# A change to a kernel

A Trainium2 kernel in raw Bass for eight cores. Each change is traced through the code before it is run; then its result is given, and at the end why.

## The inputs

From the reference program:

~~~python
kernel_name = 'mk_adaln_d1_jaxref_2048_075c8a'
~~~

The reference program's inputs, by name, type and shape, before any split over the cores:

~~~text
L0_attn_x: float32 [4, 2048, 2048]
L0_attn_wq: float32 [2048, 2048]
L0_attn_wk: float32 [2048, 2048]
L0_attn_wv: float32 [2048, 2048]
L0_attn_wo: float32 [2048, 2048]
L0_ffn_w1: float32 [8192, 2048]
L0_ffn_w2: float32 [8192, 2048]
L0_ffn_w3: float32 [2048, 8192]
L0_c: float32 [4, 2048]
L0_wmod: float32 [2048, 12288]
~~~

## The kernel

This version passes the check below. Parts that the changes do not touch are left out, as marked.

~~~python
import math
from contextlib import ExitStack
import numpy as np
import concourse.bass as bass
import concourse.mybir as mybir
from concourse.bass_utils import run_bass_kernel_spmd
F32 = mybir.dt.float32
BF16 = mybir.dt.bfloat16
AF = mybir.ActivationFunctionType
ALU = mybir.AluOpType
AX = mybir.AxisListType
B, T, D, NH, HD = 4, 2048, 2048, 16, 128
DFF = 8192
NKC = D // 128
NFC = DFF // 128
OWN = 1024
NTT = OWN // 128
SCALE_S = 1.0 / math.sqrt(HD)
MAGIC = 12582912.0
MODV = (2, 4, 3, 5)
# ... lines 21 to 28 left out
NU = NH * NTT
def unit_items(u):
    h, i = u // 8, u % 8
    if h < 12:
        g = h // 4 + 1
        p = [("K", h + 1, t) for t in range(4)] + [("Q", h + 1, t) for t in range(2)]
        p += [("V", g, 4 * (h % 4) + t) for t in range(4)]
        place = {0: (0, 1), 1: (2, "a"), 2: (3, "m0"), 3: (4, "a"),
                 4: (5, 6), 5: (7, "a"), 6: (8, "m1"), 7: (9, "a")}[i]
    elif h < 15:
        p = [("K", h + 1, t) for t in range(4)] + [("Q", h + 1, t) for t in range(2)]
        place = {0: (0, None), 1: (1, "a"), 2: (2, "m0"), 3: (None, "a"),
                 4: (3, None), 5: (4, "a"), 6: (5, "m1"), 7: (None, "a")}[i]
    else:
        p = []
        place = {0: (None, None), 1: (None, "a"), 2: ("m0", None), 3: (None, "a"),
                 4: (None, None), 5: (None, "a"), 6: ("m1", None), 7: (None, "a")}[i]
    out = []
    for w in place:
        if w is None or (w == "a" and u < 3):
            out.append(None)
        elif w == "a":
            out.append(("AV", (u - 3) // 2, 0))
        elif w == "m0" or w == "m1":
            out.append(("M", 2 * h + (w == "m1"), 0))
        else:
            out.append(p[w])
    return out
# ... lines 57 to 86 left out
ABS_AT = [range(9 * u // 4, min(256, 9 * (u + 1) // 4)) for u in range(NU)]
ON_DVE = [n % 9 in (1, 4, 7) for n in range(256)]
ABS_CNT = [sum(1 for m in range(n + 1) if ON_DVE[m] == ON_DVE[n]) for n in range(256)]
NABS_D = sum(ON_DVE)
NABS = 256 - NABS_D
def build(nc):
# ... lines 93 to 101 left out
    w1_d = nc.dram_tensor("w1", [NFC, 128, NKC * 128], F32, kind="ExternalInput").ap()
    w2_d = nc.dram_tensor("w2", [NFC, 128, NKC * 128], F32, kind="ExternalInput").ap()
# ... lines 104 to 107 left out
    row_d = nc.dram_tensor("modrow", [4, D], F32, kind="Internal").ap()
# ... lines 109 to 113 left out
    def sb(name, shape, dtype, kb):
        return nc.alloc_sbuf_tensor_at(name, shape, dtype, offset=base + int(kb * 1024)).ap()
# ... lines 116 to 124 left out
    cst = sb("cst", [128, 4], F32, 4.09375)
    st = sb("st", [128, 24], F32, 4.125)
    mv = sb("mv", [128, 4], F32, 4.25)
# ... lines 128 to 131 left out
    rws = sb("rws", [128, 4], F32, 4.40625)
    tk = sb("tk", [128, 16], F32, 4.4375)
# ... lines 134 to 138 left out
    qsb = sb("qsb", [128, 2 * OWN], BF16, 77)
# ... lines 140 to 163 left out
    ysb = sb("ysb", [128, NH * OWN], BF16, 5)
    wob = [sb("wo0", [128, NKC * 512], BF16, 113), sb("wo1", [128, NKC * 512], BF16, 81),
           sb("wo2", [128, NKC * 512], BF16, 37), sb("wo3", [128, NKC * 512], BF16, 53)]
    xres = sb("xres", [128, 2 * 2048], F32, 97)
    atmp = sb("atmp", [128, 1024], F32, 129)
    h2b = [sb("h2a", [128, 2048], F32, 181), sb("h2b", [128, 2048], F32, 69)]
    qtb = [sb("qta", [128, 2048], BF16, 77), sb("qtb", [128, 2048], BF16, 197)]
    gab = sb("gab", [128, 2048], F32, 189)
    cbb = sb("cbb", [128, 2048], F32, 165)
    sbb = sb("sbb", [128, 2048], F32, 173)
# ... lines 174 to 179 stand in the diff
    du1 = sb("du1", [128, 1024], F32, 201)
    mxb = sb("mxb", [128, 1024], BF16, 205)
    dgb = sb("dgb", [128, 1024], F32, 157)
    sbc = sb("sbc", [128, 1024], F32, 133)
    qt3 = [sb("qt3%d" % i, [128, 1024], F32, kb) for i, kb in enumerate((137, 153, 141, 181))]
    gbb = sb("gbb", [128, 2048], F32, 145)
# ... lines 186 to 190 left out
    PA = nc.alloc_psum_tensor("PA", [128, 2048], F32).ap()
    PB = nc.alloc_psum_tensor("PB", [128, 1024], F32).ap()
    PC = nc.alloc_psum_tensor("PC", [128, 1024], F32).ap()
    stack = ExitStack()
    def sem(name):
        return stack.enter_context(nc.semaphore(name))
    def sems(name, n):
        return [sem("%s%d" % (name, i)) for i in range(n)]
    ld_small, x_ld, mod_ld = sem("ld_small"), sems("x_ld", 4), sems("mod_ld", 4)
    wv_ld, wr_ld, abs_ld = sem("wv_ld"), sems("wr_ld", 5), sems("abs_ld", 4)
    wo_ld, row_st, y_st, y_ld = sems("wo_ld", 4), sem("row_st"), sems("y_st", 2), sem("y_ld")
# ... lines 202 to 214 stand in the diff
    v_bd, v_qt, v_q3, v_acc, v_out = sem("v_bd"), sem("v_qt"), sem("v_q3"), sem("v_acc"), sem("v_out")
    a_m3, a_q3 = sem("a_m3"), sem("a_q3")
    a_rope, a_silu, a_std, a_ln, a_exp = (
        sem("a_rope"), sem("a_silu"), sem("a_std"), sem("a_ln"), sem("a_exp"))
    a_abs, a_std2, a_qs, a_sq2 = sem("a_abs"), sem("a_std2"), sem("a_qs"), sem("a_sq2")
    a_rt, a_qm, a_q12, a_mg, a_su, a_sqh, a_bd = (
        sem("a_rt"), sem("a_qm"), sem("a_q12"), sem("a_mg"), sem("a_su"), sem("a_sqh"), sem("a_bd"))
    p_sq, p_init = sem("p_sq"), sem("p_init")
    pe_mod, pe_ln, pe_g, pe_s, pe_t = (
        sem("pe_mod"), sem("pe_ln"), sem("pe_g"), sem("pe_s"), sem("pe_t"))
    pe_ws, pe_wo, pe_qt, pe_du, pe_f, pe_bd = (
        sem("pe_ws"), sem("pe_wo"), sem("pe_qt"), sem("pe_du"), sem("pe_f"), sem("pe_bd"))
    pe_f2, pe_acc = sem("pe_f2"), sem("pe_acc")
    def part(t, i, n):
        return t[:, i * n:(i + 1) * n]
# ... lines 230 to 234 left out
    q123 = q12.rearrange("p (k s) -> p k s", k=NKC)
    U1 = [PA[:, 0:1024], PB[:, :]]
    U2 = [PA[:, 1024:2048], PC[:, :]]
    ACC = [part(PA, i, 512) for i in range(4)] + [part(PB, i, 512) for i in range(2)] + G
    w1f = w1_d.rearrange("a p n -> (a p n)")
    w2f = w2_d.rearrange("a p n -> (a p n)")
# ... lines 241 to 246 left out
        for it in items:
            n = INDEX[it]
            need[n % 2] = max(need[n % 2], FREED[n])
        return need
    def chunk(n):
# ... lines 252 to 258 stand in the diff
        e.dma_start(out=idf[:, :], in_=eye_d[:, :]).then_inc(ld_small, 16)
        for half in range(2):
            e.dma_start(out=rp[half][:, :], in_=pos_d[0:1, half * 1024:(half + 1) * 1024].broadcast_to(
                (64, 1024))).then_inc(ld_small, 16)
        for t in range(4):
# ... lines 264 to 277 left out
        for u in range(NU):
            for n in ABS_AT[u]:
                if n + 4 < 256:
                    e.wait_ge(v_abs if ON_DVE[n] else a_abs, ABS_CNT[n])
# ... lines 282 to 294 left out
            if u == 122:
                e.wait_ge(v_norm, 121)
                e.wait_ge(row_st, 64 * 3)
                e.dma_start(out=gab[:, :],
                            in_=row_d[0:1, :].broadcast_to((128, D))).then_inc(ga_ld, 16)
            if u in (118, 120, 124):
# ... lines 301 to 304 left out
                e.dma_start(out=ysb[:, h0 * OWN:h1 * OWN].rearrange("p (h t) -> p h t", h=h1 - h0),
                            in_=y_d[h0:h1, :, :].rearrange("h p t -> p h t")).then_inc(y_ld, 16)
        e.wait_ge(pe_g, DONE[("AV", 63, 0)])
        e.dma_start(out=part(xres, 0, 2048), in_=x_d[0:128, :]).then_inc(xr_ld[0], 16)
        e.wait_ge(a_abs, NABS)
        e.wait_ge(v_abs, NABS_D)
        e.dma_start(out=cbb[:, :], in_=row_d[1:2, :].broadcast_to((128, D))).then_inc(cs_ld, 16)
# ... lines 312 to 344 stand in the diff
        for tau in range(128):
            load_tile(tau)
        def load_x2(m):
            dgq, tt = m // 8, m % 8
            e.dma_start(out=xo[tt][:, :],
# ... lines 350 to 356 left out
        for j in range(64):
            load_tile(128 + j)
            if j == 4:
                e.wait_ge(pe_f, 256)
                e.wait_ge(row_st, 64 * 4)
                e.dma_start(out=gbb[:, :],
                            in_=row_d[3:4, :].broadcast_to((128, D))).then_inc(gb_ld, 16)
# ... lines 364 to 374 left out
        for tt in range(8):
            store_out(24 + tt)
        for tt in range(8):
            e.wait_ge(out_st[tt], 16 * 4)
    def gpsimd_program(e):
# ... lines 380 to 384 left out
        def load_piece(n):
# ... lines 386 to 388 left out
            if kind == "m":
                v, kc = MODV[i // 16] - 2, i % 16
                src = wmr_d[kc * 128:(kc + 1) * 128, v * D:(v + 1) * D]
# ... lines 392 to 404 left out
        def rotate(kind, h, t):
# ... lines 406 to 409 left out
            dst = part(ksb, h % 2, T) if kind == "K" else part(qsb, h % 2, OWN)
# ... lines 411 to 413 left out
            e.tensor_tensor(out=rt2[0:32, :], in0=src[32:64, :], in1=sinT[32:64, cs],
                            op=ALU.mult).then_inc(p_rot)
            e.tensor_tensor(out=rt2[32:64, :], in0=src[0:32, :], in1=sinT[0:32, cs],
                            op=ALU.mult).then_inc(p_rot)
            e.wait_ge(p_rot, 3 * m + 2)
            e.tensor_tensor(out=src[0:64, :], in0=src[0:64, :], in1=cosT[:, cs],
                            op=ALU.mult).then_inc(p_rot)
            e.tensor_copy(out=dst[64:128, cs], in_=src[64:128, :])
            e.wait_ge(p_rot, 3 * m + 3)
            e.tensor_tensor(out=dst[0:64, cs], in0=src[0:64, :], in1=rt2[:, :],
                            op=ALU.add).then_inc(p_kq)
# ... lines 425 to 452 left out
        e.wait_ge(a_qs, NTT)
        e.memset(sqacc[:, :], 0.0).then_inc(p_init)
        e.wait_ge(p_init, 1)
        for f in range(NFC):
# ... lines 457 to 459 left out
            e.tensor_tensor(out=sqacc[:, :], in0=sqacc[:, :], in1=ubuf[:, :],
                            op=ALU.add).then_inc(p_sq)
    def vector_program(e):
# ... lines 463 to 472 left out
        e.tensor_tensor(out=hl2[:, :, 1], in0=cvec[:, NKC:2 * NKC], in1=hl2[:, :, 0],
                        op=ALU.subtract).then_inc(v_hl)
# ... lines 475 to 479 left out
        for q in range(4):
# ... lines 481 to 486 left out
            e.tensor_scalar(out=rn[:, :], in0=ra[:, :], scalar1=R2PI, scalar2=MAGIC,
                            op0=ALU.mult, op1=ALU.add).then_inc(v_rope)
# ... lines 489 to 493 left out
            e.scalar_tensor_tensor(out=rr[:, :], in0=rn[:, :], scalar=-CW1, in1=ra[:, :],
                                   op0=ALU.mult, op1=ALU.add).then_inc(v_rope)
            for i, cw in enumerate((CW2, CW3)):
                e.wait_ge(v_rope, n + 4 + i)
                e.scalar_tensor_tensor(out=rr[:, :], in0=rn[:, :], scalar=-cw, in1=rr[:, :],
                                       op0=ALU.mult, op1=ALU.add).then_inc(v_rope)
# ... lines 500 to 504 left out
            else:
                e.tensor_scalar(out=ra[:, :], in0=rr[:, :], scalar1=-PI_F, scalar2=CW1,
                                op0=ALU.is_lt, op1=ALU.mult).then_inc(v_rope)
                e.wait_ge(v_rope, n + 7)
                e.tensor_tensor(out=rr[:, :], in0=rr[:, :], in1=ra[:, :], op=ALU.add).then_inc(v_rope)
            e.wait_ge(v_rope, n + 8)
            e.tensor_scalar(out=ra[:, :], in0=rr[:, :], scalar1=PI_F, scalar2=-CW1,
                            op0=ALU.is_gt, op1=ALU.mult).then_inc(v_rope)
            e.wait_ge(v_rope, n + 9)
            e.tensor_tensor(out=rr[:, :], in0=rr[:, :], in1=ra[:, :], op=ALU.add).then_inc(v_rope)
# ... lines 515 to 517 left out
        def ln_evict(m):
            tg, kp = m // 8, m % 8
            e.wait_ge(pe_ln, m + 1)
            for kc in (2 * kp, 2 * kp + 1):
                e.tensor_scalar(out=h_sb[:, kc * T + tg * 512:kc * T + (tg + 1) * 512],
                                in0=part(LNB[m % 6], kc % 2, 512), scalar1=modc[:, kc:kc + 1],
                                scalar2=modc[:, 16 + kc:17 + kc], op0=ALU.mult,
                                op1=ALU.add).then_inc(v_ln)
# ... lines 526 to 534 left out
        def ln_means(tg):
# ... lines 536 to 539 left out
            for q in range(4):
                e.bn_aggr(out=mv4[:, 2 * q:2 * q + 2], in_=part(st4, q, 24)).then_inc(v_ag)
        def ln_scales(tg):
# ... lines 543 to 547 left out
            e.scalar_tensor_tensor(out=ln4[:, 8:12], in0=mv4.rearrange("p (q t) -> p q t", t=2)[:, :, 0],
                                   scalar=-1.0, in1=ln4[:, 4:8], op0=ALU.mult,
                                   op1=ALU.mult).then_inc(v_rs)
            e.wait_ge(v_rs, 2 * tg + 2)
        def ln_apply(t):
# ... lines 553 to 555 left out
            e.tensor_scalar(out=xh[t % 6], in0=part(xrg, q, 2048), scalar1=ln4[:, 4 + q:5 + q],
                            scalar2=ln4[:, 8 + q:9 + q], op0=ALU.mult, op1=ALU.add).then_inc(v_xh)
# ... lines 558 to 566 left out
        e.tensor_reduce(out=modc[:, :], in_=G[0][:, 0:64].rearrange("p (n t) -> p n t", t=2),
                        axis=AX.X, op=ALU.add).then_inc(v_ca)
# ... lines 569 to 578 left out
        def add_row(i):
# ... lines 580 to 588 left out
            e.tensor_tensor(out=modacc[:, :], in0=G[n % 2], in1=modacc[:, :],
                            op=ALU.add).then_inc(g_free[n % 2])
            if i % 8 == 7:
                e.wait_ge(g_free[n % 2], FREED[n])
                if v == 0 or v == 3:
                    ng = 4 if v else 0
                    e.tensor_scalar(out=modt[:, :], in0=modacc[:, :], scalar1=0.0, scalar2=2.0,
                                    op0=ALU.is_ge, op1=ALU.mult).then_inc(v_gate)
# ... lines 597 to 599 left out
                    e.tensor_tensor(out=modacc[:, :], in0=modacc[:, :], in1=modt[:, :],
                                    op=ALU.mult).then_inc(v_gate)
# ... lines 602 to 605 left out
                    e.tensor_tensor(out=modacc[:, :], in0=modacc[:, :], in1=modt[:, :],
                                    op=ALU.mult).then_inc(v_row)
# ... lines 608 to 613 left out
        def copy_t(u):
            for hf in range(2):
                e.wait_ge(pe_t, 2 * u + hf + 1)
                e.tensor_copy(out=ptr4[:, 8 * hf:8 * hf + 8, u % 4 * 128:(u % 4 + 1) * 128],
                              in_=TB[hf].rearrange("p (k s) -> p k s", k=8)).then_inc(v_tc)
        def abs_sum(n):
            e.wait_ge(abs_ld[n % 4], 16 * (n // 4 + 1))
            e.tensor_reduce(out=accw[:, n:n + 1], in_=part(absr, n % 4, 1024), axis=AX.X,
                            op=ALU.add, apply_absolute_value=True).then_inc(v_abs)
        for u in range(NU):
            e.wait_ge(pe_s, u + 1)
            e.tensor_reduce(out=nm[:, u % 4:u % 4 + 1], in_=PA[:, :], axis=AX.X, op=ALU.max,
                            negate=True).then_inc(v_max)
            e.wait_ge(v_max, u + 1)
            e.tensor_scalar_mul(out=nm[:, 4 + u % 4:5 + u % 4], in0=nm[:, u % 4:u % 4 + 1],
# ... lines 629 to 646 stand in the diff
        e.tensor_reduce(out=wss[:, 0:2], in_=accw[:, 0:256].rearrange("p (w n) -> p w n", w=2),
                        axis=AX.X, op=ALU.add).then_inc(v_ws)
        def residual(tt, c):
            xt = part(xres, tt % 2, 2048)
            if c == 0:
                e.wait_ge(xr_ld[tt % 2], 16 * (tt // 2 + 1))
            e.wait_ge(pe_wo, 4 * tt + 2 * c + 2)
            if tt or c:
                e.wait_ge(v_x2, 2 * tt + c)
            e.tensor_tensor(out=atmp[:, :], in0=part(PA, c, 1024), in1=part(gab, c, 1024),
                            op=ALU.mult).then_inc(v_ev)
# ... lines 658 to 682 stand in the diff
            e.wait_ge(v_h2, 2 * tt + 1)
            e.scalar_tensor_tensor(out=h2, in0=h2, scalar=mv[:, 3:4], in1=sbb[:, :],
                                   op0=ALU.mult, op1=ALU.add).then_inc(v_h2)
            e.wait_ge(v_h2, 2 * tt + 2)
            if tt:
                e.wait_ge(v_tk, 6 * tt)
            e.tensor_reduce(out=tk[:, 1:2], in_=h2, axis=AX.X, op=ALU.max,
                            apply_absolute_value=True).then_inc(v_mx2)
        def token_scale(tt):
            n = 6 * tt
            if tt == 0:
                e.wait_ge(pe_ws, 1)
                e.tensor_scalar(out=wsm[:, 0:2], in0=G[0][:, 0:2], scalar1=1.0 / (DFF * D),
                                scalar2=1e-5, op0=ALU.mult, op1=ALU.max).then_inc(v_ws)
                e.wait_ge(v_ws, 2)
                e.reciprocal(out=rws[:, 0:2], in_=wsm[:, 0:2]).then_inc(v_ws)
            e.wait_ge(a_rt, tt + 1)
            e.reciprocal(out=tk[:, 3:4], in_=tk[:, 2:3]).then_inc(v_tk)
            e.wait_ge(v_mx2, tt + 1)
            e.wait_ge(v_tk, n + 1)
            e.tensor_scalar(out=tk[:, 4:5], in0=tk[:, 1:2], scalar1=tk[:, 3:4], scalar2=1e-5,
                            op0=ALU.mult, op1=ALU.max).then_inc(v_tk)
            e.wait_ge(v_tk, n + 2)
            e.reciprocal(out=tk[:, 5:6], in_=tk[:, 4:5]).then_inc(v_tk)
# ... lines 707 to 709 left out
            e.tensor_scalar(out=tk[:, 6:7], in0=tk[:, 5:6], scalar1=tk[:, 3:4], scalar2=127.0,
                            op0=ALU.mult, op1=ALU.mult).then_inc(v_tk)
            e.tensor_scalar(out=d1c[:, tt:tt + 1], in0=tk[:, 4:5], scalar1=wsm[:, 0:1],
                            scalar2=1.0 / 127.0, op0=ALU.mult, op1=ALU.mult).then_inc(v_tk)
            e.tensor_scalar(out=d2c[:, tt:tt + 1], in0=tk[:, 4:5], scalar1=wsm[:, 1:2],
                            scalar2=1.0 / 127.0, op0=ALU.mult, op1=ALU.mult).then_inc(v_tk)
# ... lines 716 to 718 left out
            e.tensor_scalar_mul(out=dg1[tt % 2][:, :], in0=idf[:, :],
                                scalar1=d1c[:, tt:tt + 1]).then_inc(v_dg)
        def put_du(tt):
            e.wait_ge(pe_du, tt + 1)
            e.tensor_copy(out=part(du1, tt, 128), in_=G[1][:, 0:128]).then_inc(v_du)
        e.wait_ge(ga_ld, 16)
# ... lines 725 to 738 stand in the diff
            elif tau >= 131 and tau % 16 == 2:
                e.wait_ge(pe_acc, 8 * ((tau - 131) // 16 + 1))
            elif tau >= 131:
                e.wait_ge(pe_f2, 15 * ((tau - 131) // 16) + (tau - 131) % 16 + 1)
# ... lines 743 to 749 stand in the diff
            e.tensor_scalar_min(out=tn, in0=tn, scalar1=1.0).then_inc(v_tern)
        def gate_mult(f):
            e.wait_ge(pe_f, 4 * f + 4)
            e.wait_ge(a_su, f + 1)
            e.tensor_tensor(out=part(hff, f, OWN), in0=ubuf[:, :], in1=U2[f % 2],
                            op=ALU.mult).then_inc(v_h)
            e.wait_ge(v_h, f + 1)
            if f:
                e.wait_ge(v_mx, 2 * f)
                e.tensor_tensor(out=mxb[:, :], in0=mxb[:, :], in1=part(hff, f, OWN),
                                op=ALU.max).then_inc(v_mx)
            else:
                e.tensor_copy(out=mxb[:, :], in_=part(hff, 0, OWN)).then_inc(v_mx)
# ... lines 763 to 772 stand in the diff
                gate_mult(f - 1)
            if f == NFC - 1:
                e.wait_ge(a_abs, NABS + 128)
                e.tensor_reduce(out=wss[:, 2:3], in_=accw[:, 256:384], axis=AX.X,
                                op=ALU.add).then_inc(v_ws)
                e.wait_ge(pe_ws, 2)
                e.tensor_scalar(out=wsm[:, 2:3], in0=PA[:, 0:1], scalar1=1.0 / (DFF * D),
                                scalar2=1e-5, op0=ALU.mult, op1=ALU.max).then_inc(v_ws)
                e.wait_ge(v_ws, 5)
                e.reciprocal(out=rws[:, 2:3], in_=wsm[:, 2:3]).then_inc(v_ws)
            if f < NFC - 1:
                make_tern(2 * f + 2)
            e.wait_ge(pe_f, 4 * f + 2)
            if f:
                e.wait_ge(p_sq, f)
            e.tensor_tensor(out=ubuf[:, :], in0=U1[f % 2], in1=du1[:, :],
                            op=ALU.mult).then_inc(v_u1)
            make_tern(2 * f + 3 if f < NFC - 1 else 128)
        gate_mult(NFC - 1)
        e.wait_ge(pe_bd, 1)
        e.tensor_reduce(out=mxt, in_=PA[:, 0:512].bitcast(BF16).rearrange("p (t n) -> p t n", t=8),
                        axis=AX.X, op=ALU.max, apply_absolute_value=True).then_inc(v_bd)
        e.wait_ge(v_bd, 1)
        e.tensor_tensor(out=mxt, in0=mxt, in1=d2c[:, :], op=ALU.mult).then_inc(v_bd)
# ... lines 797 to 801 left out
        e.scalar_tensor_tensor(out=s3, in0=ainv, scalar=127.0, in1=d2c[:, :], op0=ALU.mult,
                               op1=ALU.mult).then_inc(v_bd)
        e.wait_ge(v_bd, 5)
        e.tensor_tensor(out=dgb.rearrange("p (t n) -> p t n", t=8),
                        in0=idf.unsqueeze(1).broadcast_to((128, 8, 128)),
                        in1=s3.unsqueeze(2).broadcast_to((128, 8, 128)), op=ALU.mult).then_inc(v_bd)
        make_tern(129)
# ... lines 809 to 811 left out
        def quant3(k3):
            if k3 == 3:
                e.wait_ge(pe_bd, 3)
            elif k3 % 2 and k3 >= 4:
                e.wait_ge(a_q3, k3 // 2 - 1)
            e.tensor_tensor(out=qt3[k3 % 4][:, :], in0=part(hff, k3, OWN), in1=sbc[:, :],
                            op=ALU.mult).then_inc(v_qt)
            if k3 % 2 == 0:
                e.wait_ge(v_qt, k3 + 1)
                e.tensor_scalar(out=part(hff, k3, OWN), in0=qt3[k3 % 4][:, :], scalar1=MAGIC,
                                scalar2=MAGIC, op0=ALU.add, op1=ALU.subtract).then_inc(v_q3)
        def out_scale():
            e.tensor_tensor(out=dd, in0=d2c[:, :], in1=d2c[:, :], op=ALU.mult).then_inc(v_bd)
            e.wait_ge(pe_bd, 3)
            e.wait_ge(v_bd, 8)
            e.scalar_tensor_tensor(out=ms, in0=PB[:, 0:8], scalar=1.0 / DFF, in1=dd, op0=ALU.mult,
                                   op1=ALU.mult).then_inc(v_bd)
        def out_scale2():
# ... lines 830 to 832 left out
            e.tensor_tensor(out=m3, in0=mxt, in1=rs3, op=ALU.mult).then_inc(v_bd)
            e.wait_ge(v_bd, 11)
            e.tensor_scalar(out=m3, in0=m3, scalar1=1e-5, scalar2=1.0 / 127.0, op0=ALU.max,
                            op1=ALU.mult).then_inc(v_bd)
# ... lines 837 to 840 left out
        def finish(m):
# ... lines 842 to 845 left out
            e.scalar_tensor_tensor(out=part(etmp, m % 2, 512), in0=ACC[tt], scalar=m3[:, tt:tt + 1],
                                   in1=part(gbb, dgq, 512), op0=ALU.mult,
                                   op1=ALU.mult).then_inc(v_acc)
            e.wait_ge(x2_ld[tt], 16 * (dgq + 1))
            e.wait_ge(v_acc, m + 1)
            e.tensor_tensor(out=xo[tt][:, :], in0=xo[tt][:, :], in1=part(etmp, m % 2, 512),
                            op=ALU.add).then_inc(v_out)
# ... lines 853 to 865 left out
    def scalar_program(e):
# ... lines 867 to 870 left out
        for j in range(2):
            e.activation(out=tab[:, 5 + 2 * j:6 + 2 * j], in_=tab[:, j:j + 1], func=AF.Identity,
                         scale=tab[:, 4:5]).then_inc(a_rope)
        e.wait_ge(a_rope, 3)
        e.activation(out=tab[:, 6:7], in_=tab[:, 5:6], func=AF.Exp, scale=-1.0 / 64.0).then_inc(a_rope)
        e.activation(out=tab[:, 7:8], in_=tab[:, 7:8], func=AF.Exp, scale=-1.0 / 64.0).then_inc(a_rope)
        e.wait_ge(a_rope, 5)
        e.activation(out=tab[:, 7:8], in_=tab[:, 7:8], func=AF.Identity,
                     scale=tab[:, 2:3]).then_inc(a_rope)
# ... lines 880 to 884 left out
        def ln_std(tg):
# ... lines 886 to 888 left out
            e.activation(out=ln4[:, 0:4], in_=mv4.rearrange("p (q t) -> p q t", t=2)[:, :, 1],
                         func=AF.Sqrt, bias=cst[:, 0:1]).then_inc(a_std)
        def ln_evict(m):
            tg, kp = m // 8, m % 8
            e.wait_ge(pe_ln, m + 1)
            for kc in (2 * kp, 2 * kp + 1):
                e.activation(out=h_sb[:, kc * T + tg * 512:kc * T + (tg + 1) * 512],
                             in_=part(LNB[m % 6], kc % 2, 512), func=AF.Identity,
                             scale=modc[:, kc:kc + 1], bias=modc[:, 16 + kc:17 + kc]).then_inc(a_ln)
        def evict(it):
# ... lines 899 to 903 left out
            if it[0] in "KQ":
# ... lines 905 to 907 left out
                e.activation(out=raw[m % 2][:, :], in_=ps[:, :],
                             func=AF.Identity).then_inc(g_free[n % 2])
            elif it[0] == "V":
                _, g, t = it
                e.activation(out=part(part(vsb, g % 2, NKC * 512), t, 512), in_=ps[:, :],
                             func=AF.Identity).then_inc(g_free[n % 2])
            else:
# ... lines 915 to 919 left out
                else:
                    dst = part(part(ysb, 15, OWN), p - 60, 256)
                e.activation(out=dst, in_=ps[:, 0:256], func=AF.Identity).then_inc(g_free[n % 2])
# ... lines 923 to 937 left out
        def abs_sum(n, buf, ld, cnt):
            e.wait_ge(ld, cnt)
            e.activation(out=buf, in_=buf, func=AF.Abs, accum_out=accw[:, n:n + 1]).then_inc(a_abs)
        for u in range(NU):
            if u:
                evict(unit_items(u - 1)[1])
# ... lines 944 to 946 left out
            e.activation(out=part(pex, u % 2, 2048), in_=PA[:, :], func=AF.Exp,
                         bias=nm[:, 4 + u % 4:5 + u % 4], scale=SCALE_S,
                         accum_out=lsum[:, u % 4:u % 4 + 1]).then_inc(a_exp)
            evict(unit_items(u)[0])
            for n in ABS_AT[u]:
                if not ON_DVE[n]:
# ... lines 953 to 958 stand in the diff
                e.wait_ge(pe_qt, 2 * tt - 2)
            e.activation(out=qtb[tt % 2][:, :], in_=h2b[tt % 2][:, :], func=AF.Square,
                         accum_out=tk[:, 7:8]).then_inc(a_sq2)
            e.wait_ge(a_sq2, tt + 1)
            e.activation(out=tk[:, 2:3], in_=tk[:, 7:8], func=AF.Sqrt, scale=1.0 / D,
                         bias=cst[:, 1:2]).then_inc(a_rt)
        def quantise(tt):
            e.wait_ge(v_tk, 6 * tt + 4)
            e.activation(out=h2b[tt % 2][:, :], in_=h2b[tt % 2][:, :], func=AF.Identity,
                         scale=tk[:, 6:7], bias=cst[:, 2:3]).then_inc(a_qm)
            e.wait_ge(a_qm, tt + 1)
            e.activation(out=qtb[tt % 2][:, :], in_=h2b[tt % 2][:, :], func=AF.Identity,
                         bias=cst[:, 3:4]).then_inc(a_qs)
        def copy_q(tt):
            for hf in range(2):
                e.wait_ge(pe_qt, 2 * tt + hf + 1)
# ... lines 975 to 1011 stand in the diff
            if f < NFC - 1:
                round_w(2 * f + 2)
            e.wait_ge(v_u1, f + 1)
            e.activation(out=ubuf[:, :], in_=ubuf[:, :], func=AF.Silu).then_inc(a_su)
            round_w(2 * f + 3 if f < NFC - 1 else 128)
        square_h(NFC - 1)
        round_w(129)
        for j in range(62):
            if j < 16:
                for k3 in (4 * j + 1, 4 * j + 3):
                    e.wait_ge(v_qt, k3 + 1)
                    e.activation(out=qt3[k3 % 4][:, :], in_=qt3[k3 % 4][:, :], func=AF.Identity,
                                 bias=cst[:, 2:3]).then_inc(a_m3)
                    e.wait_ge(a_m3, k3 // 2 + 1)
                    e.activation(out=part(hff, k3, OWN), in_=qt3[k3 % 4][:, :], func=AF.Identity,
                                 bias=cst[:, 3:4]).then_inc(a_q3)
            if j == 1:
                e.wait_ge(v_bd, 9)
                e.activation(out=ms, in_=ms, func=AF.Sqrt, bias=cst[:, 1:2]).then_inc(a_bd)
            round_w(130 + j)
    def tensor_program(e):
        e.wait_ge(v_hl, 4)
        for m in range(8):
            e.wait_ge(mod_ld[m % 4], 16 * (m // 4 + 1))
            for nt in range(4):
                c = 4 * m + nt
                for kc in range(NKC):
                    i = e.matmul(G[0][:, 2 * c:2 * c + 2],
                                 part(mring, m % 4, NKC * 512)[:, kc * 512 + nt * 128:
                                                               kc * 512 + (nt + 1) * 128],
                                 part(hl, kc, 2), start=(kc == 0), stop=(kc == NKC - 1))
            i.then_inc(pe_mod)
        def ln_transpose(tg, kps):
            e.wait_ge(v_xh, 4 * tg + 4)
            for kp in kps:
# ... lines 1047 to 1051 left out
                for kc in (2 * kp, 2 * kp + 1):
                    for tq in range(4):
                        i = e.matmul(part(LNB[m % 6], 4 * (kc % 2) + tq, 128),
                                     part(xh[(4 * tg + tq) % 6], kc, 128), idb[:, :],
# ... lines 1056 to 1060 left out
        def project(kind, h, t):
            n = INDEX[(kind, h, t)]
            bank_wait(n)
            if kind == "V":
                if t == 0:
                    e.wait_ge(wv_ld, 64 * (h + 1))
                for kc in range(NKC):
                    i = e.matmul(G[n % 2], h_sb[:, kc * T + t * 128:kc * T + (t + 1) * 128],
                                 part(wvb, kc, 512), start=(kc == 0), stop=(kc == NKC - 1))
            else:
# ... lines 1071 to 1073 left out
                for kc in range(NKC):
                    i = e.matmul(G[n % 2], part(part(wrg, pc % 5, 2048), kc, 128),
                                 h_sb[:, kc * T + t * 512:kc * T + (t + 1) * 512],
                                 start=(kc == 0), stop=(kc == NKC - 1))
            i.then_inc(pe_g)
        def weigh_values(p):
# ... lines 1080 to 1082 left out
            if p % 16 == 0:
                for b, cnt in enumerate(freed_for([("V", h // 4, t) for t in range(16)])):
# ... lines 1085 to 1092 left out
        def mod_rows(i):
            n = INDEX[("M", i, 0)]
            bank_wait(n)
            for r in range(2):
                pc = PIECE[("m", 2 * i + r)]
                kc = (2 * i + r) % 16
                e.wait_ge(wr_ld[pc % 5], 16 * (pc // 5 + 1))
                for j in range(4):
                    ins = e.matmul(G[n % 2][32 * j:32 * j + 32, :], part(smat, kc, 32),
# ... lines 1102 to 1104 left out
        def item(it):
            if it is None:
                return
            if it[0] == "AV":
                weigh_values(it[1])
            elif it[0] == "M":
                mod_rows(it[1])
            else:
                project(*it)
        def scores(u):
# ... lines 1115 to 1119 left out
            for kb in range(4):
                ins = e.matmul(part(PA, kb, 512), part(part(qsb, h % 2, OWN), i, 128),
                               part(part(ksb, h % 2, T), kb, 512), start=True, stop=True)
            ins.then_inc(pe_s)
        def transpose_p(u):
            e.wait_ge(v_norm, u + 1)
            for hf in range(2):
                if u:
                    e.wait_ge(v_tc, 2 * u - 1 + hf)
                for j in range(8):
                    i = e.matmul(part(TB[hf], j, 128), part(part(pex, u % 2, 2048), 8 * hf + j, 128),
# ... lines 1131 to 1133 left out
        for tg in range(4):
            e.wait_ge(a_ln, 8 * tg + 8)
            e.wait_ge(v_ln, 8 * tg + 8)
            project("K", 0, tg)
            if tg < 2:
                project("Q", 0, tg)
            for t in range(4):
                project("V", 0, 4 * tg + t)
                if tg < 3 and t:
# ... lines 1143 to 1151 stand in the diff
        def transpose_q(tt):
            e.wait_ge(a_qs, tt + 1)
            for hf in range(2):
                if tt:
                    e.wait_ge(a_q12, 2 * tt - 1 + hf)
                for j in range(8):
                    i = e.matmul(part(TB[hf], j, 128), part(qtb[tt % 2], 8 * hf + j, 128),
                                 idb[:, :], is_transpose=True)
                i.then_inc(pe_qt)
# ... lines 1161 to 1165 left out
        for b, cnt in enumerate(freed_for([("AV", p, 0) for p in range(60, 64)])):
            e.wait_ge(g_free[b], cnt)
        e.wait_ge(a_exp, NU)
        for tt in range(NTT):
            for c in range(4):
                if tt == 0:
                    e.wait_ge(wo_ld[c], 64)
                else:
                    e.wait_ge(v_ev, 2 * tt - 1 + c // 2)
                for kc in range(NKC):
                    i = e.matmul(part(PA, c, 512),
                                 ysb[:, kc * OWN + tt * 128:kc * OWN + (tt + 1) * 128],
                                 part(wob[c], kc, 512), start=(kc == 0), stop=(kc == NKC - 1))
                i.then_inc(pe_wo)
                if tt == 0 and c == 1:
                    e.wait_ge(v_ws, 1)
                    e.matmul(G[0][:, 0:2], onf[:, :], wss[:, 0:2], start=True,
                             stop=True).then_inc(pe_ws)
# ... lines 1184 to 1205 stand in the diff
                    e.matmul(PA[:, 0:1], onf[:, :], wss[:, 2:3], start=True,
                             stop=True).then_inc(pe_ws)
        e.wait_ge(v_mx, 2 * NFC)
        e.wait_ge(v_ws, 5)
        for tt in range(8):
            i = e.matmul(part(PA[:, 0:512].bitcast(BF16), tt, 128), part(mxb, tt, 128), idb[:, :],
# ... lines 1212 to 1218 left out
        for tt in range(8):
# ... lines 1220 to 1222 left out
        for j in range(64):
            dgq, g = j // 16, j % 16
            e.wait_ge(v_tern, 128 + j + 1)
# ... lines 1226 to 1228 left out
            tn = part(tern, (128 + j) % 3, 2048)
            for tt in range(8):
                if g == 0 and dgq:
                    e.wait_ge(v_acc, 8 * (dgq - 1) + tt + 1)
                for k in range(4):
                    k3 = 4 * g + k
                    i = e.matmul(ACC[tt], hff[:, k3 * OWN + tt * 128:k3 * OWN + (tt + 1) * 128],
                                 part(tn, k, 512), start=(k3 == 0), stop=(k3 == NFC - 1))
# ... lines 1237 to 1247 left out
def _host_prep(inputs, b, half):
    x = np.asarray(inputs["L0_attn_x"][b])
    own = half * OWN
# ... lines 1251 to 1262 left out
def _host_weights(inputs):
    w3 = np.asarray(inputs["L0_ffn_w3"])
    wmod = np.asarray(inputs["L0_wmod"])
    sa_ca = wmod[:, 0:2 * D].reshape(NKC, 128, 8, 512).transpose(2, 1, 0, 3)
    return {
        "wq": _til(inputs["L0_attn_wq"], D, D),
        "wk": _til(inputs["L0_attn_wk"], D, D),
# ... lines 1270 to 1285 left out
    for core in range(8):
# ... lines 1287 to 1292 left out
    for core in range(8):
# ... lines 1294 to 1297 left out
~~~

## The check

Each version is built for the chip and then run in the instruction-level simulator with its race detector on. The run must end, and the outputs must be finite and agree with the reference within bounds. A version can fail by a data race, a semaphore race, a deadlock, NaN or inf, wrong values, a read of memory that it has not written, or a refusal by the build. The simulator fills memory that was never written with NaN and refuses most reads of bytes that still belong to an earlier tile.

## Change 1, to the kernel above

~~~diff
--- before.py
+++ after.py
@@ -174,6 +174,7 @@
     hff = sb("hff", [128, NFC * OWN], BF16, 5)
     q12 = sb("q12", [128, NKC * OWN], BF16, 133)
     wld = sb("wld", [128, 4 * 1024], F32, 165)
+    wld0 = sb("wld0", [128, 4 * 1024], F32, 113)
     sqacc = sb("sqacc", [128, 1024], F32, 181)
     tern = sb("tern", [128, 3 * 2048], BF16, 185)
     ubuf = sb("ubuf", [128, 1024], F32, 197)
@@ -202,13 +203,15 @@
     ga_ld, cs_ld, gb_ld = sem("ga_ld"), sem("cs_ld"), sem("gb_ld")
     xr_ld, x2_st = sems("xr_ld", 2), sems("x2_st", 2)
     w_ld, x2_ld, out_st = sems("w_ld", 4), sems("x2_ld", 8), sems("out_st", 8)
+    w0_ld = sems("w0_ld", 2)
     v_const, v_rope, v_hl, v_ca = sem("v_const"), sem("v_rope"), sem("v_hl"), sem("v_ca")
     v_bn, v_ag, v_rs, v_xh, v_ln = sem("v_bn"), sem("v_ag"), sem("v_rs"), sem("v_xh"), sem("v_ln")
     g_free = sems("g_free", 2)
     p_rot, p_kq, v_abs = sem("p_rot"), sem("p_kq"), sem("v_abs")
     v_max, v_bias, v_gate = sem("v_max"), sem("v_bias"), sem("v_gate")
     v_rec, v_norm, v_tc, v_row = sem("v_rec"), sem("v_norm"), sem("v_tc"), sem("v_row")
-    v_ws, v_ev, v_x2, v_bn2, v_ag2 = sem("v_ws"), sem("v_ev"), sem("v_x2"), sem("v_bn2"), sem("v_ag2")
+    v_ws, v_ev, v_x2 = sem("v_ws"), sem("v_ev"), sem("v_x2")
+    a_st2, a_mean = sem("a_st2"), sem("a_mean")
     v_rs2, v_h2, v_mx2, v_tk = sem("v_rs2"), sem("v_h2"), sem("v_mx2"), sem("v_tk")
     v_dg, v_du = sem("v_dg"), sem("v_du")
     v_t, v_tern, v_u1, v_h, v_mx = sem("v_t"), sem("v_tern"), sem("v_u1"), sem("v_h"), sem("v_mx")
@@ -252,7 +255,14 @@
         return flat[n // 128][(n % 128) * 131072:(n % 128 + 1) * 131072].rearrange(
             "(p n) -> p n", p=128)
     def ring_of(tau, hf):
-        return 3 * tau + hf if tau < 128 else 384 + 2 * (tau - 128) + hf
+        if tau >= 128:
+            return 380 + 2 * (tau - 128) + hf
+        return 3 * tau + hf - 4 if tau >= 2 else tau
+    def weights(tau, hf):
+        return part(wld0, 2 * tau + hf, 1024) if tau < 2 else part(wld, ring_of(tau, hf) % 4, 1024)
+    RING = [(tau, 2) for tau in range(2)]
+    RING += [(tau, hf) for tau in range(2, 128) for hf in range(3)]
+    RING += [(tau, hf) for tau in range(128, 192) for hf in range(2)]
     def sync_program(e):
         e.dma_start(out=cvec[:, 0:NKC], in_=cvec_d[:, :]).then_inc(ld_small, 16)
         e.dma_start(out=tab[:, 0:3], in_=fr_d[:, :]).then_inc(ld_small, 16)
@@ -312,33 +322,37 @@
         e.dma_start(out=sbb[:, :], in_=row_d[2:3, :].broadcast_to((128, D))).then_inc(cs_ld, 16)
         e.dma_start(out=part(xres, 1, 2048), in_=x_d[128:256, :]).then_inc(xr_ld[1], 16)
         for tt in range(NTT):
+            if tt == NTT - 1:
+                e.wait_ge(pe_wo, 4 * tt + 1)
+                for tau in range(2):
+                    for hf in range(2):
+                        e.dma_start(out=weights(tau, hf), in_=part((w1_d, w2_d)[tau][0], hf,
+                                                                   1024)).then_inc(w0_ld[tau], 16)
             e.wait_ge(v_x2, 2 * tt + 2)
             e.dma_start(out=x2_d[tt * 128:(tt + 1) * 128, :],
                         in_=part(xres, tt % 2, 2048)).then_inc(x2_st[tt % 2], 16)
             if tt + 2 < NTT:
                 e.wait_ge(x2_st[tt % 2], 16 * (tt // 2 + 1))
-                e.wait_ge(v_h2, 2 * tt + 1)
+                e.wait_ge(v_h2, 2 * tt + 2)
                 e.dma_start(out=part(xres, tt % 2, 2048),
                             in_=x_d[(tt + 2) * 128:(tt + 3) * 128, :]).then_inc(xr_ld[tt % 2], 16)
         def slot_free(n):
             m = n - 4
             if m < 0:
                 e.wait_ge(v_h2, 2 * NTT)
-            elif m < 384 and m % 3 == 2:
-                e.wait_ge(a_abs, NABS + m // 3 + 1)
-            elif m < 384:
-                e.wait_ge(v_t, 2 * (m // 3) + m % 3 + 1)
+            elif RING[m][1] == 2:
+                e.wait_ge(a_abs, NABS + RING[m][0] + 1)
             else:
-                e.wait_ge(v_t, 256 + m - 384 + 1)
+                e.wait_ge(v_t, 2 * RING[m][0] + RING[m][1] + 1)
         def load_tile(tau):
             src = (w1_d, w2_d)[tau % 2][tau // 2] if tau < 128 else w3_d[tau - 128]
-            for hf in range(2):
+            for hf in range(2 if tau >= 2 else 0):
                 n = ring_of(tau, hf)
                 slot_free(n)
                 e.dma_start(out=part(wld, n % 4, 1024),
                             in_=part(src, hf, 1024)).then_inc(w_ld[n % 4], 16)
             if tau < 128:
-                n = 3 * tau + 2
+                n = ring_of(tau, 2)
                 slot_free(n)
                 e.dma_start(out=part(wld, n % 4, 1024),
                             in_=chunk(256 + tau)).then_inc(w_ld[n % 4], 16)
@@ -629,18 +643,18 @@
                                 scalar1=SCALE_S).then_inc(v_bias)
             if u:
                 unit_evict(unit_items(u - 1)[1])
-            if u:
-                copy_t(u - 1)
+            for n in ABS_AT[u]:
+                if ON_DVE[n]:
+                    abs_sum(n)
             e.wait_ge(a_exp, u + 1)
             e.reciprocal(out=lsum[:, 4 + u % 4:5 + u % 4],
                          in_=lsum[:, u % 4:u % 4 + 1]).then_inc(v_rec)
             e.wait_ge(v_rec, u + 1)
             e.tensor_scalar_mul(out=part(pex, u % 2, 2048), in0=part(pex, u % 2, 2048),
                                 scalar1=lsum[:, 4 + u % 4:5 + u % 4]).then_inc(v_norm)
+            if u:
+                copy_t(u - 1)
             unit_evict(unit_items(u)[0])
-            for n in ABS_AT[u]:
-                if ON_DVE[n]:
-                    abs_sum(n)
         copy_t(NU - 1)
         e.wait_ge(a_abs, NABS)
         e.wait_ge(v_abs, NABS_D)
@@ -658,25 +672,15 @@
             e.wait_ge(v_ev, 2 * tt + c + 1)
             e.tensor_tensor(out=part(xt, c, 1024), in0=part(xt, c, 1024), in1=atmp[:, :],
                             op=ALU.add).then_inc(v_x2)
-        def stats2(tt):
-            xt = part(xres, tt % 2, 2048)
-            e.wait_ge(v_x2, 2 * tt + 2)
-            if tt:
-                e.wait_ge(v_h2, 2 * tt)
-            for c in range(4):
-                i = e.bn_stats(out=st[:, c * 6:(c + 1) * 6], in_=part(xt, c, 512))
-            i.then_inc(v_bn2)
-            e.wait_ge(v_bn2, tt + 1)
-            e.bn_aggr(out=mv[:, 0:2], in_=st[:, :]).then_inc(v_ag2)
         def modulate(tt):
             h2 = h2b[tt % 2][:, :]
             if tt == 0:
                 e.wait_ge(cs_ld, 32)
             if tt >= 2:
                 e.wait_ge(a_qs, tt - 1)
-            e.wait_ge(v_ag2, tt + 1)
+            e.wait_ge(a_mean, tt + 1)
             e.scalar_tensor_tensor(out=h2, in0=part(xres, tt % 2, 2048), scalar=mv[:, 0:1],
-                                   in1=cbb[:, :], op0=ALU.subtract, op1=ALU.mult).then_inc(v_h2)
+                                   in1=cbb[:, :], op0=ALU.add, op1=ALU.mult).then_inc(v_h2)
             e.wait_ge(a_std2, tt + 1)
             e.reciprocal(out=mv[:, 3:4], in_=mv[:, 2:3]).then_inc(v_rs2)
             e.wait_ge(v_rs2, tt + 1)
@@ -725,14 +729,13 @@
         for tt in range(NTT + 1):
             if tt < NTT:
                 residual(tt, 0)
+                residual(tt, 1)
             if tt:
                 token_scale(tt - 1)
-            if tt < NTT:
-                residual(tt, 1)
-                stats2(tt)
-                modulate(tt)
             if tt >= 2:
                 put_du(tt - 2)
+            if tt < NTT:
+                modulate(tt)
         def make_tern(tau):
             if 3 <= tau < 131:
                 e.wait_ge(pe_f, 2 * (tau - 3) + 2)
@@ -743,7 +746,7 @@
             tn = part(tern, tau % 3, 2048)
             for hf in range(2):
                 e.wait_ge(a_mg, 2 * tau + hf + 1)
-                e.tensor_scalar(out=part(tn, hf, 1024), in0=part(wld, ring_of(tau, hf) % 4, 1024),
+                e.tensor_scalar(out=part(tn, hf, 1024), in0=weights(tau, hf),
                                 scalar1=MAGIC, scalar2=-1.0, op0=ALU.subtract,
                                 op1=ALU.max).then_inc(v_t)
             e.wait_ge(v_t, 2 * tau + 2)
@@ -763,10 +766,10 @@
             e.wait_ge(v_mx, 2 * f + 1)
             e.scalar_tensor_tensor(out=mxb[:, :], in0=part(hff, f, OWN), scalar=-1.0,
                                    in1=mxb[:, :], op0=ALU.mult, op1=ALU.max).then_inc(v_mx)
-        e.wait_ge(a_qs, NTT)
+        e.wait_ge(a_qs, NTT - 1)
         make_tern(0)
+        make_tern(1)
         put_du(NTT - 1)
-        make_tern(1)
         e.wait_ge(v_du, NTT)
         for f in range(NFC):
             if f:
@@ -953,6 +956,26 @@
                     abs_sum(n, part(absr, n % 4, 1024), abs_ld[n % 4], 16 * (n // 4 + 1))
         evict(unit_items(NU - 1)[1])
         evict(("AV", 63, 0))
+        def stats2(tt):
+            xt = part(xres, tt % 2, 2048)
+            e.wait_ge(v_x2, 2 * tt + 2)
+            if tt >= 2:
+                e.wait_ge(pe_qt, 2 * tt - 2)
+            if tt:
+                e.wait_ge(a_std2, tt)
+            e.activation(out=qtb[tt % 2][:, :], in_=xt, func=AF.Identity,
+                         accum_out=tk[:, 8:9]).then_inc(a_st2)
+            if tt:
+                e.wait_ge(v_h2, 2 * tt)
+            e.wait_ge(a_st2, 2 * tt + 1)
+            e.activation(out=mv[:, 0:1], in_=tk[:, 8:9], func=AF.Identity,
+                         scale=-1.0 / D).then_inc(a_mean)
+            e.wait_ge(a_mean, tt + 1)
+            e.activation(out=qtb[tt % 2][:, :], in_=xt, func=AF.Square, bias=mv[:, 0:1],
+                         accum_out=mv[:, 1:2]).then_inc(a_st2)
+            e.wait_ge(a_st2, 2 * tt + 2)
+            e.activation(out=mv[:, 2:3], in_=mv[:, 1:2], func=AF.Sqrt, scale=1.0 / D,
+                         bias=cst[:, 0:1]).then_inc(a_std2)
         def square2(tt):
             e.wait_ge(v_h2, 2 * tt + 2)
             if tt >= 2:
@@ -975,37 +998,43 @@
                 e.activation(out=q123[:, 8 * hf:8 * hf + 8, tt * 128:(tt + 1) * 128],
                              in_=TB[hf].rearrange("p (k s) -> p k s", k=8),
                              func=AF.Identity).then_inc(a_q12)
-        for tt in range(NTT + 1):
-            if tt:
-                quantise(tt - 1)
-            if tt >= 2:
-                copy_q(tt - 2)
-            if tt < NTT:
-                e.wait_ge(v_ag2, tt + 1)
-                e.activation(out=mv[:, 2:3], in_=mv[:, 1:2], func=AF.Sqrt,
-                             bias=cst[:, 0:1]).then_inc(a_std2)
-                square2(tt)
-        copy_q(NTT - 1)
         def round_w(tau):
             col = tau % 2 if tau < 128 else 2
             if tau == 0:
                 e.wait_ge(v_ws, 3)
             elif tau == 128:
                 e.wait_ge(v_ws, 6)
+            if tau < 2:
+                e.wait_ge(w0_ld[tau], 32)
             for hf in range(2):
                 n = ring_of(tau, hf)
-                e.wait_ge(w_ld[n % 4], 16 * (n // 4 + 1))
-                e.activation(out=part(wld, n % 4, 1024), in_=part(wld, n % 4, 1024),
-                             func=AF.Identity, scale=rws[:, col:col + 1],
-                             bias=cst[:, 2:3]).then_inc(a_mg)
-            if tau < 128:
-                n = 3 * tau + 2
-                abs_sum(256 + tau, part(wld, n % 4, 1024), w_ld[n % 4], 16 * (n // 4 + 1))
+                if tau >= 2:
+                    e.wait_ge(w_ld[n % 4], 16 * (n // 4 + 1))
+                e.activation(out=weights(tau, hf), in_=weights(tau, hf), func=AF.Identity,
+                             scale=rws[:, col:col + 1], bias=cst[:, 2:3]).then_inc(a_mg)
+            if 2 <= tau < 128:
+                sum_w3(tau)
+        def sum_w3(tau):
+            n = ring_of(tau, 2)
+            abs_sum(256 + tau, part(wld, n % 4, 1024), w_ld[n % 4], 16 * (n // 4 + 1))
         def square_h(f):
             e.wait_ge(v_h, f + 1)
             e.activation(out=ubuf[:, :], in_=part(hff, f, OWN), func=AF.Square).then_inc(a_sqh)
-        round_w(0)
-        round_w(1)
+        for tt in range(NTT + 1):
+            if tt == NTT - 1:
+                round_w(0)
+                round_w(1)
+            if tt < NTT:
+                stats2(tt)
+            if tt:
+                quantise(tt - 1)
+            if tt >= 2:
+                copy_q(tt - 2)
+            if tt < NTT:
+                square2(tt)
+        copy_q(NTT - 1)
+        sum_w3(0)
+        sum_w3(1)
         for f in range(NFC):
             if f:
                 square_h(f - 1)
@@ -1143,9 +1172,9 @@
                     ln_transpose(tg + 1, ((0, 1), (2, 3), (4, 5, 6, 7))[t - 1])
         for u in range(NU):
             scores(u)
+            item(unit_items(u)[0])
             if u:
                 transpose_p(u - 1)
-            item(unit_items(u)[0])
             item(unit_items(u)[1])
         transpose_p(NU - 1)
         weigh_values(63)
@@ -1184,22 +1213,28 @@
                 if tt >= 2 and c == 3:
                     transpose_q(tt - 2)
         transpose_q(NTT - 2)
+        def product(f, w, us, th):
+            tn = part(tern, (2 * f + w) % 3, 2048)
+            for kc in range(NKC):
+                i = e.matmul(part(us[f % 2], th, 512), part(tn, kc, 128),
+                             q12[:, kc * OWN + th * 512:kc * OWN + (th + 1) * 512],
+                             start=(kc == 0), stop=(kc == NKC - 1))
+            i.then_inc(pe_f)
+        e.wait_ge(a_q12, 8)
+        e.wait_ge(v_ev, 16)
+        for w, us in enumerate((U1, U2)):
+            e.wait_ge(v_tern, w + 1)
+            product(0, w, us, 0)
         transpose_q(NTT - 1)
         e.wait_ge(a_q12, 16)
-        e.wait_ge(v_ev, 16)
         e.wait_ge(v_du, NTT)
         for f in range(NFC):
             for w, us in enumerate((U1, U2)):
                 e.wait_ge(v_tern, 2 * f + w + 1)
                 if f >= 2:
                     e.wait_ge((v_u1, v_h)[w], f - 1)
-                tn = part(tern, (2 * f + w) % 3, 2048)
-                for th in range(2):
-                    for kc in range(NKC):
-                        i = e.matmul(part(us[f % 2], th, 512), part(tn, kc, 128),
-                                     q12[:, kc * OWN + th * 512:kc * OWN + (th + 1) * 512],
-                                     start=(kc == 0), stop=(kc == NKC - 1))
-                    i.then_inc(pe_f)
+                for th in range(0 if f else 1, 2):
+                    product(f, w, us, th)
                 if f == NFC - 1 and w == 0:
                     e.wait_ge(v_h, NFC - 1)
                     e.wait_ge(v_ws, 4)
~~~

### Trace

1. Hunks in order.
 - `wld0`: 16 KiB at 113. `w0_ld` (2), `a_st2` and `a_mean` are added; `v_bn2` and `v_ag2` are dropped.
 - `ring_of`, `weights`, `RING`: new numbering of the `wld` slots.
 - Sync: tiles 0 and 1 load early, before the last `x2` store; the refill of `xres` waits `v_h2` 2tt+2; `slot_free` and `load_tile` follow `RING`.
 - Vector, attention: `abs_sum` moves earlier and `copy_t(u-1)` moves after the normalisation.
 - Vector, phase 2: `stats2` is removed, `modulate` adds a negated mean, and the order of the calls changes.
 - Vector, FFN: `make_tern` reads `weights`; the `a_qs` wait drops to 7; `make_tern(1)` precedes `put_du(7)`.
 - Scalar: new `stats2`; `round_w` is split from `sum_w3`; tiles 0 and 1 are rounded before `stats2(7)`.
 - Tensor: `item` goes before `transpose_p`; `product` is new, with th=0 of f=0 hoisted before `transpose_q(7)`; `pe_f` is incremented in a new order.

2. Is `wld0` free? It covers 113..129 KiB: `wvb` and `wo0` (both 113..129), and `hff` blocks 54 to 61. The load waits `e.wait_ge(pe_wo, 4 * tt + 1)` = 29, the end of (tt=7, c=0), the last matmul on `wob[0]`. `xres` ends at 113 and `atmp` starts at 129. `hff` block 54 is written by `gate_mult(54)`, after `make_tern(0)` and `make_tern(1)` on the same engine, whose reads of `wld0` are waited out by the `v_t` 2tau+2 wait in `make_tern`. Two DMAs of 16 on each `w0_ld[tau]` meet the wait of 32 only together. Closed.

3. Ring numbers. tau=0 and tau=1 with hf=2 give n=0 and n=1; tau=2 gives 2, 3, 4; tau=127, hf=2 gives 379; tau=128 gives 380. `RING` holds 2+378+128 entries with the same indices. For m=0 the refill waits `a_abs` NABS+1, which is `sum_w3(0)`; for m=2 it waits `v_t` 5; for m=380 it waits 257. `sum_w3(0)`, `sum_w3(1)`, then tau=2 onward keep `a_abs` in tau order. n<4 waits `v_h2` 16, after the last reads of `cbb` and `sbb`. Closed.

4. `stats2` on the Scalar engine. Its scratch `qtb[tt%2]` waits `pe_qt` 2tt-2, the end of `transpose_q(tt-2)`. The first pass increments `a_st2` to 2tt+1, waited before `tk[:,8:9]` is read. `mv[:,0:1]` is rewritten only after `v_h2` 2tt. The Square pass is waited at 2tt+2 before the Sqrt. The ScalarE form `func(scale*in+bias)` in the Trainium skill gives (x-mean)², and scale 1/D gives the variance. `modulate` adds the negated mean, so its sign agrees. The refill's `v_h2` 2tt+2 lies behind the reciprocal, hence behind `a_std2`, so both reads of `xres` are over. The removed `v_x2` wait on Vector is replaced through `a_mean`. Closed.

5. Is there a cycle in phase 2? At ACT tt=7, `round_w(0)` needs `v_ws` 3 (from `token_scale(0)`) and `w0_ld`, hence PE (7,0), hence `v_ev` 13 from `residual(6,0)`. None of these needs ACT's iteration 7. `stats2(7)` needs `pe_qt` 12 from `transpose_q(5)` at PE (7,3), which needs `a_qs` 6, done in ACT iteration 6. `put_du(tt-2)` follows `residual(tt,1)`, which PE has already served. No cycle.

6. `a_qs` lowered to 7: does `tern` touch live bytes? Slot 0 is 185..189, inside `h2b[0]` (181..189), last used by `quantise(6)`, which is `a_qs` 7. Slots 1 and 2 are 189..197, that is `gab`, last read before `v_ev` 16, which Vector itself waits for in `residual(7,1)`. `h2b[1]` is at 69. Closed.

7. Attention order. `transpose_p(u-1)` waits `v_norm` u, given in Vector trip u-1. `copy_t(u-1)` now follows the norm of u, which needs `a_exp` u+1, hence `scores(u)`, which PE issues first. AV for units 2p and 2p+1 is the second item at u=2p+3; `copy_t(2p+1)` runs in Vector trip 2p+2. Some waits of `scores`, the exp and `bank_wait` are left out; the printed lines show no cycle.

8. The hoisted products: are their inputs ready? `a_q12` 8 means `copy_q(0..3)`, tokens 0..511, exactly th=0. `v_ev` 16 frees PA. They write `U1[0]` th 0 = PA[0:512] and `U2[0]` th 0 = PA[1024:1536]. `v_tern` 1 and 2 come before `put_du(7)` on Vector, so PE is not held by it. `transpose_q(7)` then serves `put_du(7)`. No cycle.

9. What does a `pe_f` value mean now? `product` ends with `i.then_inc(pe_f)`. For f=0:
 - pe_f=1: w=0, th=0.
 - pe_f=2: w=1, th=0 (hoisted, before `transpose_q(7)`).
 - pe_f=3: w=0, th=1, because `for th in range(0 if f else 1, 2)` leaves only th=1.
 - pe_f=4: w=1, th=1.

 From f=1 on, the order is w0th0, w0th1, w1th0, w1th1, so 4f+2 again means that both halves of w=0 are done.

10. Who waits on pe_f=2? Vector at f=0: `e.wait_ge(pe_f, 4 * f + 2)` is 2, then `in0=U1[f % 2]` reads PA[0:1024] whole. PA[512:1024] is written by the w=0, th=1 product, whose increment is the third. Does another wait cover it? Vector's previous waits are `put_du(7)` (`pe_du` 8, given by work PE issues before that product), `v_du` 8, and `make_tern(2)`, which waits `a_mg` 5 and 6 and, with tau=2 under 3, no `pe_f`. `a_mg` 5 and 6 come from `round_w(2)`, which waits `w_ld`; `copy_q(7)` before it waits `pe_qt` 16 from `transpose_q(7)`, again before the product. Nothing on any path follows the third product. The read and the PE write of PA columns 512..1023 are unordered, and they share a PSUM bank, where the PSUM page warns of a collision between engines.

11. A second instance. `make_tern(3)` has `e.wait_ge(pe_f, 2 * (tau - 3) + 2)` = 2 and writes `tern` slot 0, which product (0, w=0, th=1) still reads through `part(tern, 0, 2048)`. Only two th=0 products are covered, so this WAR is open too. `make_tern(4)` waits 4, which covers both halves of tau=1. `gate_mult(0)` waits 4: right.

12. Could timing hide it? After `copy_q(7)` ACT still runs two `sum_w3` and the rounding of tile 2, and Vector then runs `make_tern(2)`, while the product is 16 matmuls of 512 columns. In time the product probably ends first, so values may come out right; no semaphore states that order, and a detector that follows waits has no edge.

13. Forecast. The early loads, the ring and the moved statistics close. The fault is the reordered `pe_f` at f=0: the wait for 2 no longer covers the second half of `U1[0]`, nor the last read of `tern` slot 0. The missing order is certain on every schedule, and wrong values would only be its consequence. A data race is the expected result, first on PA[512:1024].

Verdict before the run: it fails with a data race (chance of passing: 7 in 100).

### Result

The version failed with a data race.

~~~text
PsumBankConflict: PSUM bank conflict (core 0): DVE READ(PA) and the earlier PE WRITE(PA) both use PSUM bank 1, partitions 0-31, and nothing orders them: the earlier instruction is PE instruction #7865 and engine DVE is only synchronized with PE instructions through #7849.
Prior Instruction I-20160 :  PE Matmult out=[dt.float32@PA_set+512:[[2048, 128], [1, 512]]] in=[dt.bfloat16@q12_108_set+15872:[[16384, 128], [1, 512]], dt.bfloat16@tern_112_set+1920:[[6144, 128], [1, 128]]] start_tensor_calc=False stop_tensor_calc=True tile_size=(128, 128) tile_position=(0, 0)  update:S[pe_f]++1
Current Instruction I-5827 : DVE TensorTensor out=[dt.float32@ubuf_113_set:[[1024, 128], [1, 1024]]] in=[dt.float32@PA_set:[[2048, 128], [1, 1024]], dt.float32@du1_114_set:[[1024, 128], [1, 1024]]] op=AluOpType.mult  update:S[v_u1]++1
~~~

## Trying a fix

Steps 9 to 11 found it. The PE instruction #7865 writes PA+512 from q12+15872 and tern+1920, so it ends the third product; DVE is ordered only through #7849, sixteen matmuls earlier. Both waits for 2, before U1[0] and in make_tern(3), must become 3.

~~~diff
--- before.py
+++ after.py
@@ -739,5 +739,5 @@
         def make_tern(tau):
             if 3 <= tau < 131:
-                e.wait_ge(pe_f, 2 * (tau - 3) + 2)
+                e.wait_ge(pe_f, max(3, 2 * (tau - 3) + 2))
             elif tau >= 131 and tau % 16 == 2:
                 e.wait_ge(pe_acc, 8 * ((tau - 131) // 16 + 1))
@@ -786,5 +786,5 @@
             if f < NFC - 1:
                 make_tern(2 * f + 2)
-            e.wait_ge(pe_f, 4 * f + 2)
+            e.wait_ge(pe_f, max(3, 4 * f + 2))
             if f:
                 e.wait_ge(p_sq, f)
~~~

Count 3 arrives with the last matmul of product (0, w=0, th=1), which completes U1[0] and the last read of tern slot 0. Later waits keep 4, 6 and up. That product needs v_tern 1, a_q12 16 and v_du 8, all given before Vector waits, so no cycle appears. The main risk is a fault further on in the FFN, in the new ring numbering or a left-out line, that the early stop concealed; the printed counts agree there. Chance of passing: 90 in 100.

The patched version passed the check.

The run confirms that count 3 orders the `U1[0]` read and leaves no later fault in the simulator; the patched version was not run on a chip. It cures the fault and gives up only the overlap of that read with the third product. "Both waits for 2 [...] must become 3" is too strong: `make_tern(3)` follows the raised `ubuf` wait on Vector's queue, so its own hunk adds no order, and no run tested either hunk alone.

## Why change 1 failed

The deciding rule is the message's: two engines that use one PSUM bank in the same 32-partition quadrant need an order. Before the change both halves of w=0 ran first, so a count of 2 covered them, and the reuse of `tern` slot 0 as well. The hoist put w=1, th=0 second, so the second half of w=0 gives only the third increment.

A chip is exposed too: the PSUM page says such overlaps raise an error and mostly give readers wrong data. Timing might hide it there (not run).

The trace in hindsight. Steps 9 and 10 decided it, and they hold. Step 10 relied on `pe_du` increments whose lines are left out; the message bears it out, since synchronisation stops one product short. Step 11's open reuse of `tern` slot 0 was real in the failing version, though the message does not name it; in the patched version the wait before `ubuf` already closes it. Step 7 left unprinted waits open; the patched version keeps that attention order and passes in the simulator. Step 12's guess that the product probably ends first in time stays untested.

To carry over. When part of a loop's first trip is hoisted, recount the shared semaphore increment by increment for that trip, and check every consumer's threshold, here both the PSUM read and the reuse of the weight slot.
